# A change to a kernel

A Trainium2 kernel in raw Bass. Each change is traced through the code before it is run; then its result is given, and at the end why.

## The inputs

The reference program's inputs, by name, type and shape:

~~~text
x: float32 [16, 256, 256]
cond_1024: float32 [16, 256]
L0_cond_conv_b: float32 [256]
L0_cond_Wp: float32 [256, 128]
L0_cond_bp: float32 [128]
L0_cond_Ws: float32 [256, 64]
L0_cond_bs: float32 [64]
L0_cond_A_log: float32 [64]
L0_cond_dt_log: float32 [64]
L0_cond_Wo: float32 [64, 256]
L0_cond_bo: float32 [256]
L1_cond_Wx: float32 [256, 256]
L1_cond_Wh: float32 [256, 256]
L1_cond_b: float32 [256]
~~~

## The kernel

This version passes the check below.

~~~python
import concourse.bass as bass
from concourse import mybir
from contextlib import ExitStack
FP32 = mybir.dt.float32
ACT = mybir.ActivationFunctionType
ALU = mybir.AluOpType
SQUARE_SCALE = 0.5188665390014648
LOG1P = [(-0.042396362870931625, 0.8761447668075562), (-0.7386612892150879, 0.7267640233039856),
         (-1.2038626670837402, 0.11630015820264816), (0.5237411260604858, 0.29748833179473877)]
P = 128
B, T, D, N, TAPS = 16, 256, 256, 64, 16
Q = 32
W = 2 * Q
TILES = P // Q
BH = B // 2
STEPS = 16
BLOCKS = T // STEPS
HALVES = 2 * BLOCKS
COLS = STEPS * B
HCOLS = COLS // 2
JCOLS = STEPS * BH
GROUPS = [4, 4] + [2] * (BLOCKS - 2)
EARLY = 3
CHUNK = 4 * BH
CHUNKS = STEPS // 4
SLOT = JCOLS + CHUNK
OUT_RING = 4
V_TAPS, V_W4, V_BP, V_BS, V_LOGS, V_BO, V_B, V_CONVB, V_COLS = 0, 32, 64, 66, 67, 69, 71, 73, 75
WPS = 2 * N + N
TAPS_AT_FIRST = (0, 1, 2, 3, 3)
AHEAD = 3, 8
TAPS_AT = (8, 8, 9, 9, 10, 11, 11, 12, 13, 13, 14, 15), (0, 1, 3, 4)
def vector_taps(n):
    return [(s, h) for s in range(4 * GROUPS[n], TAPS) for h in range(2)]
def build(nc, xb, xp, x4, x4_first, vec, Wps, Wo, Wxh, out):
    ctx = ExitStack()
    with ctx:
        def sb(name, shape, dt=FP32):
            return ctx.enter_context(nc.sbuf_tensor(name, shape, dt))
        def sem(name):
            return ctx.enter_context(nc.semaphore(name))
        params = sb("params", [P, V_COLS])
        Wps_sb = sb("Wps_sb", [P, 2, WPS])
        Wo_sb = sb("Wo_sb", [P, 2, D])
        Wxh_sb = sb("Wxh_sb", [P, 2, 2, D])
        Wx_sb, Wh_sb = Wxh_sb[:, 0, :, :], Wxh_sb[:, 1, :, :]
        ident = sb("ident", [P, Q])
        diag = sb("diag", [P, 4, 2 * TILES, Q])
        zeros = sb("zeros", [P, P])
        b_cols = sb("b_cols", [P, 2, HCOLS])
        shifts = sb("shifts", [P, len(LOG1P)])
        warm = sb("warm", [P, len(LOG1P)])
        logs_abs = sb("logs_abs", [P, 2])
        logs_exp = sb("logs_exp", [P, 2])
        logs_sq = sb("logs_sq", [P, len(LOG1P), 2])
        logs_sp = sb("logs_sp", [P, 2])
        dt_A = sb("dt_A", [P, 1])
        decay = sb("decay", [P, 1])
        decays = sb("decays", [P, BH, STEPS + 1])
        bp2 = sb("bp2", [P, 2])
        x_sb = sb("x_sb", [P, 2, 2, T * BH])
        x_now = sb("x_now", [P, 2, 2, JCOLS])
        early4 = sb("early4", [P, 2, EARLY * CHUNKS, TILES, 2, CHUNK])
        slots4 = sb("slots4", [P, 2, TILES, 2, SLOT])
        conv_acc = sb("conv_acc", [P, 2, 2, JCOLS])
        conv = sb("conv", [P, 2, 2, JCOLS])
        z_abs = sb("z_abs", [P, P])
        z_relu = sb("z_relu", [P, P])
        z_exp = sb("z_exp", [P, P])
        z_sq = sb("z_sq", [P, len(LOG1P), P])
        z_log = sb("z_log", [P, P])
        z_tanh = sb("z_tanh", [P, P])
        state = sb("state", [P, BH, STEPS + 1])
        y = sb("y", [P, STEPS, BH])
        x1 = sb("x1", [P, 2, 2, HCOLS])
        h = sb("h", [P, 2, STEPS, B])
        out_sb = sb("out_sb", [P, OUT_RING, 2, HCOLS])
        BANK = 512
        psum = ctx.enter_context(nc.psum_tensor("psum", [P, 8 * BANK], FP32))
        banks = [psum[:, q * BANK:(q + 1) * BANK] for q in range(8)]
        rec_ps = [banks[0:2], banks[2:4]]
        conv_ps = [bank[:, 0:COLS].rearrange("p (j n) -> p j n", j=2) for bank in banks[4:6]]
        z_ps, x1_ps = banks[6:8]
        params_in, Wps_in, Wo_in, Wxh_in = [sem("in_" + n) for n in ("params", "Wps", "Wo", "Wxh")]
        x_early_in = [sem(f"x_early_in{n}") for n in range(4)]
        x_in = [sem(f"x_in{n}") for n in range(BLOCKS // 2)]
        x_now_in = sem("x_now_in")
        early_in = [[sem(f"early_in{n}{k}") for k in range(2)] for n in range(EARLY)]
        slot_in = sem("slot_in")
        quarter_in = sem("quarter_in")
        stored = [sem(f"stored{r}") for r in range(OUT_RING)]
        cleared = sem("cleared")
        warmed = sem("warmed")
        ident_ready = sem("ident_ready")
        shifts_ready = sem("shifts_ready")
        Wo_zeroed = sem("Wo_zeroed")
        diag_ready = sem("diag_ready")
        b_ready = sem("b_ready")
        bp_ps_ready = sem("bp_ps_ready")
        bp_ready = sem("bp_ready")
        u_ready = sem("u_ready")
        logs_act = sem("logs_act")
        consts = sem("consts")
        conv_summed = [sem(f"conv_summed{k}") for k in range(2)]
        conv_read = [sem(f"conv_read{k}") for k in range(2)]
        conv_step = [sem(f"conv_step{k}") for k in range(2)]
        conv_ready = [sem(f"conv_ready{k}") for k in range(2)]
        z_ready = sem("z_ready")
        abs_ready = sem("abs_ready")
        relu_ready = sem("relu_ready")
        exp_ready = sem("exp_ready")
        squares_ready = sem("squares_ready")
        tanh_ready = sem("tanh_ready")
        tail_step = sem("tail_step")
        carried = sem("carried")
        y_ready = sem("y_ready")
        output_ready = sem("output_ready")
        x1_ready = sem("x1_ready")
        prefilled = [sem(f"prefilled{p}") for p in range(2)]
        mm_ready = [sem(f"mm_ready{m}") for m in range(2)]
        h_ready = [sem(f"h_ready{m}") for m in range(2)]
        out_ready = sem("out_ready")
        block = ctx.enter_context(nc.Block())
        TAIL, SCANNED_IN = 16, 6
        F = len(LOG1P)
        CLEARED = 4
        def wait_steps(engine, n, s):
            engine.wait_ge(mm_ready[0], STEPS * n + s + 1)
        def wait_summed(engine, k, n):
            if n < 3:
                engine.wait_ge(conv_summed[k], n + 1)
            else:
                wait_steps(engine, n - 3, 6 if k else 4)
        def wait_projected(engine, n):
            if n < 2:
                engine.wait_ge(z_ready, n + 1)
            else:
                wait_steps(engine, n - 2, 13)
        def wait_outputs(engine, n):
            if n < 1:
                engine.wait_ge(output_ready, n + 1)
            else:
                wait_steps(engine, n - 1, 10)
        @block.sync
        def _(sp):
            def load_early(n, k):
                sp.dma_start(early4[:, k, n * CHUNKS:(n + 1) * CHUNKS, :, :, :].rearrange("p h c j n -> p (h c j n)"),
                             x4_first[n, :, k]).then_inc(early_in[n][k], 16)
            def load_early_half():
                sp.dma_start(early4[:, 1, 2:CHUNKS, :, :, :].rearrange("p h c j n -> p (h c j n)"),
                             x4_first[0, :, 1, 2 * TILES * 2 * CHUNK:]).then_inc(early_in[0][1], 16)
            def load_slots(n):
                if n > 3:
                    wait_summed(sp, 1, n - 1)
                sp.dma_start(slots4[:, :, :, :, :].rearrange("p k c j n -> p (k c j n)"),
                             x4[n].rearrange("p k n -> p (k n)")).then_inc(slot_in, 16)
            def load_quarter(n, i):
                k, c = i // 2, i % 2 * 2
                if i == 3:
                    sp.wait_ge(quarter_in, 16 * 3)
                sp.dma_start(slots4[:, k, c:c + 2, :, :].rearrange("p c j n -> p (c j n)"),
                             x4[n, :, k, c * 2 * SLOT:(c + 2) * 2 * SLOT]).then_inc(slot_in if i == 3 else quarter_in, 16)
            def load_x(p):
                sp.dma_start(x_sb[:, :, :, 2 * p * JCOLS:2 * (p + 1) * JCOLS],
                             xp[p].rearrange("p (k j n) -> p k j n", k=2, j=2)).then_inc(x_in[p], 16)
            def load_x_early(n):
                sp.dma_start(x_sb[:, :, :, n * JCOLS:(n + 1) * JCOLS],
                             xb[n].rearrange("p (k j n) -> p k j n", k=2, j=2)).then_inc(x_early_in[n], 16)
            def load_x_now(n):
                wait_projected(sp, n - 1)
                sp.dma_start(x_now[:, :, :, :].rearrange("p k j n -> p (k j n)"), xb[n]).then_inc(x_now_in, 16)
            def store(i):
                sp.wait_ge(out_ready, i + 1)
                sp.dma_start(out[i], out_sb[:, i % OUT_RING, :, :].rearrange("p k n -> p (k n)")
                             ).then_inc(stored[i % OUT_RING], 16)
            load_early(0, 0)
            load_early_half()
            load_x_early(0)
            load_early(1, 0)
            load_early(1, 1)
            load_early(2, 0)
            load_early(2, 1)
            load_x_early(1)
            load_x_early(2)
            sp.dma_start(Wxh_sb[:, :, :, :].rearrange("p w k n -> p (w k n)"), Wxh).then_inc(Wxh_in, 16)
            load_slots(3)
            load_x_early(3)
            for n in range(BLOCKS):
                if n >= 1:
                    store(2 * n - 1)
                if n == 0:
                    wait_summed(sp, 0, 3)
                    load_quarter(4, 0)
                    wait_summed(sp, 1, 3)
                    load_quarter(4, 1)
                elif n + 4 < BLOCKS:
                    load_slots(n + 4)
                if n + 4 == BLOCKS:
                    wait_summed(sp, 1, BLOCKS - 1)
                    sp.sem_inc(slot_in, 16 * 3)
                if n % 2 and (n + 5) // 2 < BLOCKS // 2:
                    load_x((n + 5) // 2)
                store(2 * n)
                if n == 0:
                    load_quarter(4, 2)
                    wait_outputs(sp, 1)
                    load_quarter(4, 3)
                if n + 3 < BLOCKS:
                    load_x_now(n + 3)
                if n == 0:
                    load_x(2)
                if n + 3 == BLOCKS:
                    wait_projected(sp, BLOCKS - 1)
                    sp.sem_inc(x_now_in, 16 * 2)
            store(HALVES - 1)
            for r in range(OUT_RING):
                sp.wait_ge(stored[r], 16 * (HALVES // OUT_RING))
        @block.gpsimd
        def _(pool):
            pool.memset(ident[:, :], 0.0).then_inc(ident_ready, 1)
            for i, (shift, _) in enumerate(LOG1P):
                pool.memset(shifts[:, i:i + 1], shift).then_inc(shifts_ready, 1)
            for q in range(TILES):
                pool.wait_ge(ident_ready, q + 1)
                pool.affine_select(out=ident[:, :], in_=ident[:, :], compare_op=ALU.not_equal, fill=1.0,
                                   base=-q * Q, pattern=[[-1, Q]], channel_multiplier=1).then_inc(ident_ready, 1)
            def add_h(i):
                r, part = i % OUT_RING, i % 2
                if i >= OUT_RING:
                    pool.wait_ge(stored[r], 16 * (i // OUT_RING))
                for m in range(2):
                    pool.wait_ge(h_ready[m], 1 + 8 * (i + 1))
                    ins = pool.tensor_tensor(out_sb[:, r, m, :].rearrange("p (j t b) -> p j t b", j=2, t=8),
                                             x1[:, part, m, :].rearrange("p (j t b) -> p j t b", j=2, t=8),
                                             h[:, m, part * 8:part * 8 + 8, :].rearrange("p t (j b) -> p j t b", j=2), ALU.add)
                ins.then_inc(out_ready, 1)
            def carry(n):
                pool.wait_ge(tail_step, TAIL * (n + 1))
                pool.tensor_copy(state[:, :, 0], state[:, :, STEPS]).then_inc(carried, 1)
            def copy_x_now():
                pool.wait_ge(x_early_in[2], 16)
                pool.tensor_copy(x_now[:, :, :, :], x_sb[:, :, :, 2 * JCOLS:3 * JCOLS]).then_inc(x_now_in, 16)
            carry(0)
            copy_x_now()
            for n in range(BLOCKS):
                if n + 1 < BLOCKS:
                    carry(n + 1)
                add_h(2 * n)
                if n + 1 < BLOCKS:
                    add_h(2 * n + 1)
        @block.scalar
        def _(act):
            act.dma_start(params[:, :], vec).then_inc(params_in, 16)
            act.dma_start(early4[:, 1, 0:2, :, :, :].rearrange("p h c j n -> p (h c j n)"),
                          x4_first[0, :, 1, 0:2 * TILES * 2 * CHUNK]).then_inc(early_in[0][1], 16)
            act.dma_start(Wps_sb[:, :, :].rearrange("p k n -> p (k n)"), Wps).then_inc(Wps_in, 16)
            act.wait_ge(shifts_ready, F)
            nc.scalar.activation(warm[:, :], shifts[:, :], ACT.Exp)
            for j in range(2):
                act.dma_start(Wo_sb[j * N:(j + 1) * N, j, :], Wo).then_inc(Wo_in, 16)
            def evacuate(n, k):
                act.wait_ge(conv_summed[k], n + 1)
                if n:
                    wait_projected(act, n - 1)
                nc.scalar.activation(conv[:, k, :, :], conv_ps[k], ACT.Copy).then_inc(conv_ready[k], 16)
            def absolutes(n):
                wait_projected(act, n)
                if n == 0:
                    act.wait_ge(bp_ready, 1)
                else:
                    act.wait_ge(y_ready, 16 * n)
                nc.scalar.activation(z_abs[:, :], z_ps[:, 0:P], ACT.Abs, bias=bp2[:, 0:1]).then_inc(abs_ready, 1)
            def exponential(n):
                act.wait_ge(abs_ready, n + 1)
                nc.scalar.activation(z_exp[:, :], z_abs[:, :], ACT.Exp, scale=-1.0).then_inc(exp_ready, 1)
            def square(n, i):
                if i == 0:
                    act.wait_ge(exp_ready, n + 1)
                nc.scalar.activation(z_sq[:, i, :], z_exp[:, :], ACT.Square, scale=SQUARE_SCALE,
                                     bias=shifts[:, i:i + 1]).then_inc(squares_ready, 1)
            def relus(n):
                nc.scalar.activation(z_relu[:, :], z_ps[:, 0:P], ACT.Relu, bias=bp2[:, 0:1]).then_inc(relu_ready, 1)
            def tanhs(n):
                nc.scalar.activation(z_tanh[:, :], z_ps[:, P:2 * P], ACT.Tanh, bias=bp2[:, 1:2]).then_inc(tanh_ready, 1)
            def prefill(m):
                nc.scalar.activation(rec_ps[0][m][:, 0:HCOLS], b_cols[:, m, :], ACT.Copy).then_inc(prefilled[0], 8)
            act.wait_ge(params_in, 16)
            logs = params[:, V_LOGS:V_LOGS + 2]
            nc.scalar.activation(logs_abs[:, :], logs, ACT.Abs).then_inc(logs_act, 1)
            for k in range(2):
                nc.scalar.activation(h[:, k, STEPS - 1, :], params[:, V_TAPS + k * TAPS:V_TAPS + (k + 1) * TAPS],
                                     ACT.Copy).then_inc(h_ready[k], 1)
            act.wait_ge(logs_act, 1)
            nc.scalar.activation(logs_exp[:, :], logs_abs[:, :], ACT.Exp, scale=-1.0).then_inc(logs_act, 1)
            act.wait_ge(logs_act, 2)
            for i in range(F):
                nc.scalar.activation(logs_sq[:, i, :], logs_exp[:, :], ACT.Square, scale=SQUARE_SCALE,
                                     bias=shifts[:, i:i + 1]).then_inc(logs_act, 1)
            evacuate(0, 0)
            evacuate(0, 1)
            absolutes(0)
            exponential(0)
            for i in range(F):
                square(0, i)
            relus(0)
            tanhs(0)
            act.wait_ge(warmed, 1)
            act.wait_ge(b_ready, 2)
            for m in range(2):
                prefill(m)
            evacuate(1, 0)
            evacuate(1, 1)
            absolutes(1)
            exponential(1)
            square(1, 0)
            def step(n, s, m):
                act.wait_ge(mm_ready[m], STEPS * n + s + 1)
                if s % 8 == 0 and m == 0 and n >= 1:
                    act.wait_ge(out_ready, 2 * n - 1 + s // 8)
                src = rec_ps[s // 8][m][:, 0:HCOLS].rearrange("p (j t b) -> p j t b", j=2, t=8)[:, :, s % 8, :]
                nc.scalar.activation(h[:, m, s, :].rearrange("p (j b) -> p j b", j=2), src, ACT.Tanh).then_inc(h_ready[m], 1)
            for n in range(BLOCKS):
                for s in range(STEPS):
                    step(n, s, 0)
                    step(n, s, 1)
                    if n + 1 < BLOCKS:
                        if s < 3:
                            square(n + 1, s + 1)
                        if s == 3:
                            relus(n + 1)
                        if s == 4:
                            tanhs(n + 1)
                        if s in (8, 9):
                            prefill(s - 8)
                    if n + 2 < BLOCKS:
                        if s == 13:
                            absolutes(n + 2)
                        if s == 14:
                            exponential(n + 2)
                        if s == 15:
                            square(n + 2, 0)
        @block.tensor
        def _(pe):
            def conv_early(n, k):
                pe.wait_ge(early_in[n][k], 16 * (2 if n == 0 and k == 1 else 1))
                if n == 1:
                    pe.wait_ge(conv_ready[k], 16)
                to = conv_ps[k] if n < 2 else rec_ps[1][k][:, 0:COLS].rearrange("p (j n) -> p j n", j=2)
                to = to.rearrange("p j (h n) -> p h j n", n=CHUNK)
                for g in range(GROUPS[n]):
                    if n == 0 and g % 2 == 0:
                        pe.wait_ge(diag_ready, 2 * k + g // 2 + 1)
                    lo = max(0, g - n * CHUNKS)
                    first = n * CHUNKS - g
                    for q in range(TILES):
                        last = nc.tensor.matmul(to[q * Q:(q + 1) * Q, lo:], diag[:, g, k * TILES + q, :],
                                                early4[:, k, first + lo:first + CHUNKS, q, :, :],
                                                start=g == 0, stop=g == GROUPS[n] - 1, skip_group_check=True)
                last.then_inc(conv_summed[k], 1)
            def conv_group(to, src, k, g):
                first = CHUNK * (1 - g)
                for q in range(TILES):
                    last = nc.tensor.matmul(to[q * Q:(q + 1) * Q], diag[:, g, k * TILES + q, :],
                                            src[:, k, q, :, first:first + JCOLS],
                                            start=g == 0, stop=g == 1, skip_group_check=True)
                return last
            def project(f, k, w=Q):
                for c in range(P // w):
                    at = f * N + c * w % N
                    last = nc.tensor.matmul(z_ps[c * w:(c + 1) * w, f * P:(f + 1) * P].rearrange("p (b t) -> p t b", b=BH),
                                            Wps_sb[:, k, at:at + w],
                                            conv[:, k, c * w // N, :].rearrange("p (t b) -> p t b", b=BH),
                                            start=k == 0, stop=k == 1, skip_group_check=True)
                return last
            def inputs(src, k, w=Q, to=z_ps):
                for c in range(P // w):
                    at = 2 * N + c * w % N
                    last = nc.tensor.matmul(to[c * w:(c + 1) * w, 2 * P:3 * P].rearrange("p (b t) -> p t b", b=BH),
                                            Wps_sb[:, k, at:at + w],
                                            src[:, k, c * w // N, :].rearrange("p (t b) -> p t b", b=BH),
                                            start=k == 0, stop=k == 1, skip_group_check=True)
                return last
            def outputs(m, w=Q):
                to = x1_ps.rearrange("p (m j n) -> p m j n", m=2, j=2)
                for j in range(2):
                    for c in range(P // w):
                        at = m * P + c * w
                        last = nc.tensor.matmul(to[c * w:(c + 1) * w, m, j, :], Wo_sb[:, j, at:at + w],
                                                y[:, :, :].rearrange("p t b -> p (t b)"),
                                                start=True, stop=True, skip_group_check=True)
                return last
            def drive(part, i, w=Q):
                m, k = i // 2, i % 2
                for q in range(P // w):
                    at = m * P + q * w
                    nc.tensor.matmul(rec_ps[part][m][q * w:(q + 1) * w, 0:HCOLS], Wx_sb[:, k, at:at + w],
                                     x1[:, part, k, :], start=False, stop=False, skip_group_check=True)
            def step(s, m, k):
                to = rec_ps[s // 8][m][:, 0:HCOLS].rearrange("p (j t b) -> p j t b", j=2, t=8)[:, :, s % 8, :]
                before = h[:, k, (s - 1) % STEPS, :].rearrange("p (j b) -> p j b", j=2)
                for q in range(TILES):
                    at = m * P + q * Q
                    last = nc.tensor.matmul(to[q * Q:(q + 1) * Q], Wh_sb[:, k, at:at + Q], before,
                                            start=False, stop=k == 1, skip_group_check=True)
                if k == 1:
                    last.then_inc(mm_ready[m], 1)
            pe.wait_ge(cleared, 1)
            for i in range(5):
                last = nc.tensor.matmul(rec_ps[0][i % 2][:, 0:2 * P].rearrange("p (a n) -> p a n", a=2), zeros[:, :],
                                        zeros[:, :].unsqueeze(1).broadcast_to([P, 2, P]),
                                        start=True, stop=True, skip_group_check=True)
            last.then_inc(warmed, 1)
            conv_early(0, 0)
            conv_early(0, 1)
            pe.wait_ge(Wps_in, 16)
            pe.wait_ge(params_in, 16)
            for f in range(2):
                for k in range(2):
                    for c in range(2):
                        last = nc.tensor.matmul(x1_ps[c * W:(c + 1) * W, f:f + 1], Wps_sb[:, k, f * N:(f + 1) * N],
                                                params[:, V_CONVB + k:V_CONVB + k + 1], start=k == 0, stop=k == 1,
                                                skip_group_check=True)
            last.then_inc(bp_ps_ready, 1)
            for k in range(2):
                pe.wait_ge(conv_ready[k], 16)
                project(0, k, W)
            for k in range(2):
                last = project(1, k, W)
            last.then_inc(z_ready, 1)
            pe.wait_ge(x_early_in[0], 16)
            pe.wait_ge(bp_ready, 1)
            for k in range(2):
                last = inputs(x_sb[:, :, :, 0:JCOLS], k, W, x1_ps)
            last.then_inc(u_ready, 1)
            conv_early(1, 0)
            conv_early(1, 1)
            conv_early(2, 0)
            conv_early(2, 1)
            pe.wait_ge(y_ready, 16)
            pe.wait_ge(Wo_in, 32)
            pe.wait_ge(Wo_zeroed, 2)
            pe.wait_ge(bp_ready, 1)
            outputs(0, P)
            outputs(1, P).then_inc(output_ready, 1)
            pe.wait_ge(x_early_in[1], 16)
            for k in range(2):
                inputs(x_sb[:, :, :, JCOLS:2 * JCOLS], k, W)
            for k in range(2):
                pe.wait_ge(conv_ready[k], 16 * 2)
                project(0, k, W)
            for k in range(2):
                last = project(1, k, W)
            last.then_inc(z_ready, 1)
            pe.wait_ge(Wxh_in, 16)
            pe.wait_ge(prefilled[0], 16)
            pe.wait_ge(x1_ready, 8)
            for i in range(4):
                drive(0, i, P)
            with pe.Fori(0, BLOCKS) as n:
                for s in range(STEPS):
                    pe.wait_ge(h_ready[0], n * 16 + (s + 1))
                    step(s, 0, 0)
                    pe.wait_ge(h_ready[1], n * 16 + (s + 1))
                    step(s, 0, 1)
                    step(s, 1, 0)
                    step(s, 1, 1)
                    if s == 0:
                        pe.wait_ge(conv_read[1], n * 16 + 16)
                    if s == 2:
                        pe.wait_ge(slot_in, n * 16 + 16)
                    if s in (2, 3, 4, 5):
                        conv_group(conv_ps[s // 2 - 1], slots4, s // 2 - 1, s % 2)
                    if s == 4:
                        pe.wait_ge(x_now_in, n * 16 + 16)
                    if s == 6:
                        pe.wait_ge(x1_ready, n * 16 + 16)
                        drive(1, 0)
                        drive(1, 1)
                    if s == 7:
                        drive(1, 2)
                        drive(1, 3)
                        pe.wait_ge(y_ready, n * 16 + 32)
                    if s in (8, 9):
                        outputs(s - 8)
                    if s == 10:
                        inputs(x_now[:, :, :, :], 0)
                        inputs(x_now[:, :, :, :], 1)
                    if s in (11, 12):
                        project(s - 11, 0)
                        project(s - 11, 1)
                    if s == 13:
                        pe.wait_ge(x1_ready, n * 16 + 24)
                        drive(0, 0)
                    if s == 14:
                        drive(0, 1)
                        drive(0, 2)
                    if s == 15:
                        drive(0, 3)
        @block.vector
        def _(dve):
            nc.vector.memset(zeros[:, :], 0.0).then_inc(cleared, 1)
            nc.vector.memset(decays[:, :, 1:], 1.0).then_inc(cleared, 1)
            nc.vector.memset(decays[:, :, 0], 0.0).then_inc(cleared, 1)
            nc.vector.memset(state[:, :, 0], 0.0).then_inc(cleared, 1)
            nc.vector.memset(Wo_sb[N:P, 0, :], 0.0).then_inc(Wo_zeroed, 1)
            nc.vector.memset(Wo_sb[0:N, 1, :], 0.0).then_inc(Wo_zeroed, 1)
            dve.wait_ge(params_in, 16)
            dve.wait_ge(ident_ready, 1 + TILES)
            w4 = params[:, V_W4:V_W4 + 32].rearrange("p (g c) -> p g c", g=4)
            for k in range(2):
                tiles = slice(k * TILES, (k + 1) * TILES)
                for g in (0, 2):
                    nc.vector.tensor_tensor(diag[:, g:g + 2, tiles, :],
                                            ident[:, :].unsqueeze(1).unsqueeze(1).broadcast_to([P, 2, TILES, Q]),
                                            w4[:, g:g + 2, tiles].unsqueeze(3).broadcast_to([P, 2, TILES, Q]), ALU.mult
                                            ).then_inc(diag_ready, 1)
            dve.wait_ge(cleared, 1)
            for m in range(2):
                nc.vector.tensor_scalar(b_cols[:, m, :], zeros[:, :], params[:, V_B + m:V_B + m + 1], None,
                                        ALU.add).then_inc(b_ready, 1)
            def prefill(n):
                if n == 0:
                    dve.wait_ge(b_ready, 2)
                for m in range(2):
                    if n:
                        dve.wait_ge(h_ready[m], STEPS * n + 1)
                    else:
                        dve.wait_ge(conv_read[m], 16)
                    nc.vector.tensor_copy(rec_ps[1][m][:, 0:HCOLS], b_cols[:, m, :]).then_inc(prefilled[1], 8)
            def set_up(i):
                if i:
                    dve.wait_ge(consts, i)
                if i < F:
                    dve.wait_ge(logs_act, i + 3)
                    so_far = logs_sp if i else logs_exp
                    ins = nc.vector.scalar_tensor_tensor(out=logs_sp[:, :], in0=logs_sq[:, i, :], scalar=LOG1P[i][1],
                                                         in1=so_far[:, :], op0=ALU.add, op1=ALU.mult)
                elif i == F:
                    ins = nc.vector.scalar_tensor_tensor(out=logs_sp[:, :], in0=params[:, V_LOGS:V_LOGS + 2], scalar=0.0,
                                                         in1=logs_sp[:, :], op0=ALU.max, op1=ALU.add)
                elif i == F + 1:
                    ins = nc.vector.tensor_tensor(dt_A[:, :], logs_sp[:, 0:1], logs_sp[:, 1:2], ALU.mult)
                elif i == F + 2:
                    ins = nc.vector.tensor_scalar(decay[:, :], dt_A[:, :], -1.0, 1.0, ALU.mult, ALU.add)
                else:
                    ins = nc.vector.tensor_scalar(decays[:, :, :], decays[:, :, :], decay[:, :], None, ALU.mult)
                ins.then_inc(consts, 1)
            SET_UP = F + 4
            def factor(n, i):
                dve.wait_ge(squares_ready, F * n + i + 1)
                if i:
                    dve.wait_ge(tail_step, TAIL * n + i)
                so_far = z_log if i else z_exp
                nc.vector.scalar_tensor_tensor(out=z_log[:, :], in0=z_sq[:, i, :], scalar=LOG1P[i][1],
                                               in1=so_far[:, :], op0=ALU.add, op1=ALU.mult).then_inc(tail_step, 1)
            def softplus(n):
                dve.wait_ge(relu_ready, n + 1)
                dve.wait_ge(tail_step, TAIL * n + 4)
                nc.vector.tensor_tensor(z_log[:, :], z_log[:, :], z_relu[:, :], ALU.add).then_inc(tail_step, 1)
            def scan_in(n):
                dve.wait_ge(tail_step, TAIL * n + 5)
                dve.wait_ge(tanh_ready, n + 1)
                if n:
                    dve.wait_ge(carried, n)
                    dve.wait_ge(y_ready, 16 * n)
                else:
                    dve.wait_ge(u_ready, 1)
                nc.vector.scalar_tensor_tensor(out=state[:, :, 1:],
                                               in0=(z_ps if n else x1_ps)[:, 2 * P:3 * P].rearrange("p (b t) -> p b t", b=BH),
                                               scalar=params[:, V_BS:V_BS + 1],
                                               in1=z_log[:, :].rearrange("p (b t) -> p b t", b=BH),
                                               op0=ALU.add, op1=ALU.mult).then_inc(tail_step, 1)
            def scan(n):
                span = state[:, :, :].rearrange("p b t -> p (b t)")
                dve.wait_ge(tail_step, TAIL * n + SCANNED_IN)
                if n == 0:
                    dve.wait_ge(consts, SET_UP)
                    dve.wait_ge(cleared, CLEARED)
                nc.vector.tensor_tensor_scan(span, decays[:, :, :].rearrange("p b t -> p (b t)"), span, 0.0, ALU.mult,
                                             ALU.add).then_inc(tail_step, TAIL - SCANNED_IN)
            def scan_out(n):
                dve.wait_ge(tail_step, TAIL * (n + 1))
                if n:
                    wait_outputs(dve, n - 1)
                nc.vector.scalar_tensor_tensor(out=y[:, :, :].rearrange("p t b -> p b t"),
                                               in0=z_tanh[:, :].rearrange("p (b t) -> p b t", b=BH),
                                               scalar=logs_sp[:, 1:2], in1=state[:, :, 1:],
                                               op0=ALU.mult, op1=ALU.mult).then_inc(y_ready, 16)
            def residual(i, m):
                n, part = i // 2, i % 2
                if m == 0:
                    wait_outputs(dve, n)
                    dve.wait_ge(x_in[n // 2] if n > 3 else x_early_in[n], 16)
                    if i >= 2:
                        dve.wait_ge(out_ready, i - 1)
                first = (STEPS * n + 8 * part) * BH
                to = x1_ps.rearrange("p (m j n) -> p m j n", m=2, j=2)[:, m, :, part * HCOLS // 2:(part + 1) * HCOLS // 2]
                nc.vector.scalar_tensor_tensor(out=x1[:, part, m, :].rearrange("p (j n) -> p j n", j=2), in0=to,
                                               scalar=params[:, V_BO + m:V_BO + m + 1],
                                               in1=x_sb[:, m, :, first:first + 8 * BH],
                                               op0=ALU.add, op1=ALU.add).then_inc(x1_ready, 4)
            def taps_before(n):
                return sum(TAPS - 4 * GROUPS[a] - 2 for a in range(2, n))
            def tap(n, i):
                s, k = vector_taps(n)[i]
                link, last = s - 4 * GROUPS[n], s == TAPS - 1
                if i == 0:
                    dve.wait_ge(x_in[n // 2] if n > 3 else x_early_in[n], 16)
                if link == 0:
                    wait_summed(dve, k, n)
                    dve.wait_ge(conv_ready[k], 16 * n)
                elif link == 1:
                    dve.wait_ge(conv_read[k], 16 * (n - 1))
                else:
                    dve.wait_ge(conv_step[k], taps_before(n) + link - 1)
                if last:
                    wait_projected(dve, n - 1)
                first = n * JCOLS - s * BH
                if link:
                    so_far = conv_acc[:, k, :, :]
                elif n == 2:
                    so_far = rec_ps[1][k][:, 0:COLS].rearrange("p (j n) -> p j n", j=2)
                else:
                    so_far = conv_ps[k]
                at = V_TAPS + k * TAPS + TAPS - 1 - s
                ins = nc.vector.scalar_tensor_tensor(out=(conv if last else conv_acc)[:, k, :, :],
                                                     in0=x_sb[:, k, :, first:first + JCOLS], scalar=params[:, at:at + 1],
                                                     in1=so_far, op0=ALU.mult, op1=ALU.add)
                if link == 0:
                    ins.then_inc(conv_read[k], 16)
                elif last:
                    ins.then_inc(conv_ready[k], 16)
                else:
                    ins.then_inc(conv_step[k], 1)
            def add_last_half():
                i = HALVES - 1
                r = i % OUT_RING
                dve.wait_ge(stored[r], 16 * (i // OUT_RING))
                dve.wait_ge(out_ready, i)
                for first, until in ((0, 7), (7, 8)):
                    for m in range(2):
                        dve.wait_ge(h_ready[m], 1 + 8 * i + until)
                        ins = nc.vector.tensor_tensor(
                            out_sb[:, r, m, :].rearrange("p (j t b) -> p j t b", j=2, t=8)[:, :, first:until, :],
                            x1[:, 1, m, :].rearrange("p (j t b) -> p j t b", j=2, t=8)[:, :, first:until, :],
                            h[:, m, 8 + first:8 + until, :].rearrange("p t (j b) -> p j t b", j=2), ALU.add)
                ins.then_inc(out_ready, 1)
            for i in range(SET_UP):
                set_up(i)
            dve.wait_ge(bp_ps_ready, 1)
            nc.vector.tensor_tensor(bp2[:, :], x1_ps[:, 0:2], params[:, V_BP:V_BP + 2], ALU.add).then_inc(bp_ready, 1)
            for i in range(F):
                factor(0, i)
            softplus(0)
            scan_in(0)
            scan(0)
            scan_out(0)
            for i in range(AHEAD[0]):
                tap(2, i)
            residual(0, 0)
            residual(0, 1)
            for i in range(AHEAD[1]):
                tap(2, AHEAD[0] + i)
            for n in range(BLOCKS):
                for s in range(STEPS):
                    if s == 0:
                        prefill(n)
                    if n + 1 < BLOCKS and s < 4:
                        factor(n + 1, s)
                    if s == 2:
                        residual(2 * n + 1, 0)
                        residual(2 * n + 1, 1)
                    if n == 0:
                        for i in range(len(TAPS_AT_FIRST)):
                            if TAPS_AT_FIRST[i] == s:
                                tap(2, sum(AHEAD) + i)
                    elif n + 2 < BLOCKS:
                        for i in range(len(TAPS_AT[1])):
                            if TAPS_AT[1][i] == s:
                                tap(n + 2, len(TAPS_AT[0]) + i)
                    if n + 1 < BLOCKS:
                        if s == 4:
                            softplus(n + 1)
                        if s == 5:
                            scan_in(n + 1)
                            scan(n + 1)
                        if s == 6:
                            scan_out(n + 1)
                        if s == 10:
                            residual(2 * n + 2, 0)
                            residual(2 * n + 2, 1)
                    if n + 3 < BLOCKS:
                        for i in range(len(TAPS_AT[0])):
                            if TAPS_AT[0][i] == s:
                                tap(n + 3, i)
                    if n + 3 == BLOCKS and s == 8:
                        dve.wait_ge(conv_ready[1], 16 * BLOCKS)
                        dve.sem_inc(conv_read[1], 16 * 2)
                    if n + 2 == BLOCKS and s == 7:
                        dve.wait_ge(y_ready, 16 * BLOCKS)
                        dve.sem_inc(y_ready, 16)
                    if n + 1 == BLOCKS and s == STEPS - 1:
                        add_last_half()
                    if n + 1 == BLOCKS and s == 3:
                        dve.wait_ge(x1_ready, 8 * HALVES)
                        dve.sem_inc(x1_ready, 8)
def kernel(x, cond_1024, L0_cond_conv_b, L0_cond_Wp, L0_cond_bp, L0_cond_Ws, L0_cond_bs, L0_cond_A_log,
           L0_cond_dt_log, L0_cond_Wo, L0_cond_bo, L1_cond_Wx, L1_cond_Wh, L1_cond_b):
    import numpy as np
    import concourse.bacc as bacc
    from concourse.bass_utils import run_bass_kernel_spmd
    f32 = np.float32
    xt = np.asarray(x).transpose(2, 0, 1).reshape(D, 2, BH, T).transpose(0, 1, 3, 2)
    xb = xt.reshape(2, P, 2, BLOCKS, JCOLS).transpose(3, 1, 0, 2, 4).reshape(BLOCKS, P, 2 * 2 * JCOLS)
    ahead = 7
    padded = np.concatenate([np.zeros((D, 2, ahead, BH), f32), xt], axis=2).reshape(2, TILES, Q, 2, -1)
    x4 = np.zeros((BLOCKS, P, 2, TILES, 2, SLOT), f32)
    for n in range(BLOCKS):
        for q in range(4):
            first = (STEPS * n + ahead - 4 - (3 - q)) * BH
            x4[n, q * Q:(q + 1) * Q] = padded[:, :, :, :, first:first + SLOT].transpose(2, 0, 1, 3, 4)
    x4_first = x4[:EARLY, :, :, :, :, CHUNK:].reshape(EARLY, P, 2, TILES, 2, CHUNKS, CHUNK)
    x4_first = x4_first.transpose(0, 1, 2, 5, 3, 4, 6).reshape(EARLY, P, 2, -1)
    x4 = x4.reshape(BLOCKS, P, 2, -1)
    def halves(w):
        w = np.asarray(w)
        return w.reshape(2, P, -1).transpose(1, 0, 2)
    def twice(v):
        return np.tile(np.asarray(v), 2)
    cond = np.asarray(cond_1024)
    vec = np.zeros((P, V_COLS), f32)
    vec[:, V_TAPS:V_TAPS + 32] = halves(cond.T).reshape(P, 32)
    by_tile = cond.reshape(TAPS, 2 * TILES, Q)
    for q in range(4):
        for g in range(4):
            vec[q * Q:(q + 1) * Q, V_W4 + g * 8:V_W4 + (g + 1) * 8] = by_tile[TAPS - 1 - (4 * g + 3 - q)].T
    vec[:, V_BP] = twice(L0_cond_bp[:N])
    vec[:, V_BP + 1] = twice(L0_cond_bp[N:])
    vec[:, V_BS] = twice(L0_cond_bs)
    vec[:, V_LOGS] = twice(L0_cond_A_log)
    vec[:, V_LOGS + 1] = twice(L0_cond_dt_log)
    for first, v in ((V_BO, L0_cond_bo), (V_B, L1_cond_b), (V_CONVB, L0_cond_conv_b)):
        vec[:, first:first + 2] = np.asarray(v).reshape(2, P).T
    xp = xt.reshape(2, P, 2, BLOCKS // 2, 2 * JCOLS).transpose(3, 1, 0, 2, 4).reshape(BLOCKS // 2, P, -1)
    given = dict(xb=xb, xp=xp, x4=x4, x4_first=x4_first, vec=vec, Wo=L0_cond_Wo,
                 Wps=np.concatenate([halves(L0_cond_Wp), halves(L0_cond_Ws)], axis=2).reshape(P, -1),
                 Wxh=np.stack([halves(L1_cond_Wx), halves(L1_cond_Wh)], axis=1).reshape(P, -1))
    nc = bacc.Bacc("TRN2", target_bir_lowering=False, num_devices=1)
    arrays, args = {}, {}
    for name, a in given.items():
        a = np.ascontiguousarray(a, dtype=f32)
        arrays[f"in_{name}"] = a
        args[name] = nc.dram_tensor(f"in_{name}", a.shape, FP32, kind="ExternalInput").ap()
    args["out"] = nc.dram_tensor("out_dram", (HALVES, P, 2 * HCOLS), FP32, kind="ExternalOutput").ap()
    build(nc, **args)
    r = run_bass_kernel_spmd(nc, [arrays], core_ids=[0])
    got = r.results[0]["out_dram"].reshape(HALVES, P, 2, 2, 8, BH)
    return np.ascontiguousarray(got.transpose(3, 5, 0, 4, 2, 1).reshape(B, T, D))
~~~

## The check

Each version is built for the chip and then run in the instruction-level simulator with its race detector on. The run must end, and the outputs must be finite and agree with the reference within bounds. A version can fail by a data race, a semaphore race, a deadlock, NaN or inf, wrong values, a read of memory that it has not written, or a refusal by the build. The simulator fills memory that was never written with NaN and refuses most reads of bytes that still belong to an earlier tile. The race detector takes semaphore waits and drains, with what follows from them, as order. Queue order serves between TensorE's matmuls and transposes, except in the row-tile case below; on another engine it does not order a compute instruction's write after an earlier compute instruction's read, whatever the distance. It also counts as data races, when nothing orders them, two engines on one PSUM bank and 32-partition quadrant, reads included; two matmuls from different row tiles of one tiling mode into one bank and quadrant; and two Pool instructions in which different Q7 cores both read or both write the same 16 partitions, the cores being counted from each operand's start partition. A wait on an engine's compute instruction covers its earlier compute instructions. Most reads of SBUF or PSUM bytes last written under another tensor's name are refused, padding included.

## Change 1, to the kernel above

~~~diff
--- before.py
+++ after.py
@@ -41,7 +41,7 @@
             return ctx.enter_context(nc.semaphore(name))
         params = sb("params", [P, V_COLS])
         Wps_sb = sb("Wps_sb", [P, 2, WPS])
-        Wo_sb = sb("Wo_sb", [P, 2, D])
+        Wo_sb = sb("Wo_sb", [P, D])
         Wxh_sb = sb("Wxh_sb", [P, 2, 2, D])
         Wx_sb, Wh_sb = Wxh_sb[:, 0, :, :], Wxh_sb[:, 1, :, :]
         ident = sb("ident", [P, Q])
@@ -71,7 +71,7 @@
         z_log = sb("z_log", [P, P])
         z_tanh = sb("z_tanh", [P, P])
         state = sb("state", [P, BH, STEPS + 1])
-        y = sb("y", [P, STEPS, BH])
+        y = sb("y", [P, 2, STEPS, BH])
         x1 = sb("x1", [P, 2, 2, HCOLS])
         h = sb("h", [P, 2, STEPS, B])
         out_sb = sb("out_sb", [P, OUT_RING, 2, HCOLS])
@@ -93,7 +93,7 @@
         warmed = sem("warmed")
         ident_ready = sem("ident_ready")
         shifts_ready = sem("shifts_ready")
-        Wo_zeroed = sem("Wo_zeroed")
+        y_zeroed = sem("y_zeroed")
         diag_ready = sem("diag_ready")
         b_ready = sem("b_ready")
         bp_ps_ready = sem("bp_ps_ready")
@@ -118,12 +118,14 @@
         x1_ready = sem("x1_ready")
         prefilled = [sem(f"prefilled{p}") for p in range(2)]
         mm_ready = [sem(f"mm_ready{m}") for m in range(2)]
-        h_ready = [sem(f"h_ready{m}") for m in range(2)]
+        h_ready = [[sem(f"h_ready{m}_{s}") for s in range(STEPS)] for m in range(2)]
         out_ready = sem("out_ready")
         block = ctx.enter_context(nc.Block())
         TAIL, SCANNED_IN = 16, 6
         F = len(LOG1P)
         CLEARED = 4
+        def wait_h(engine, m, n, s):
+            engine.wait_ge(h_ready[m][s], n + 1 + (s == STEPS - 1))
         def wait_steps(engine, n, s):
             engine.wait_ge(mm_ready[0], STEPS * n + s + 1)
         def wait_summed(engine, k, n):
@@ -229,21 +231,33 @@
                 if i >= OUT_RING:
                     pool.wait_ge(stored[r], 16 * (i // OUT_RING))
                 for m in range(2):
-                    pool.wait_ge(h_ready[m], 1 + 8 * (i + 1))
+                    wait_h(pool, m, i // 2, part * 8 + 7)
                     ins = pool.tensor_tensor(out_sb[:, r, m, :].rearrange("p (j t b) -> p j t b", j=2, t=8),
                                              x1[:, part, m, :].rearrange("p (j t b) -> p j t b", j=2, t=8),
                                              h[:, m, part * 8:part * 8 + 8, :].rearrange("p t (j b) -> p j t b", j=2), ALU.add)
                 ins.then_inc(out_ready, 1)
+            def gate_second(n):
+                pool.wait_ge(tail_step, TAIL * (n + 1))
+                if n:
+                    wait_outputs(pool, n - 1)
+                pool.wait_ge(tanh_ready, n + 1)
+                pool.wait_ge(y_zeroed, 2)
+                pool.scalar_tensor_tensor(out=y[N:P, 1, :, :].rearrange("p t b -> p b t"),
+                                          in0=z_tanh[N:P, :].rearrange("p (b t) -> p b t", b=BH),
+                                          scalar=logs_sp[N:P, 1:2], in1=state[N:P, :, 1:],
+                                          op0=ALU.mult, op1=ALU.mult).then_inc(y_ready, 8)
             def carry(n):
                 pool.wait_ge(tail_step, TAIL * (n + 1))
                 pool.tensor_copy(state[:, :, 0], state[:, :, STEPS]).then_inc(carried, 1)
             def copy_x_now():
                 pool.wait_ge(x_early_in[2], 16)
                 pool.tensor_copy(x_now[:, :, :, :], x_sb[:, :, :, 2 * JCOLS:3 * JCOLS]).then_inc(x_now_in, 16)
+            gate_second(0)
             carry(0)
             copy_x_now()
             for n in range(BLOCKS):
                 if n + 1 < BLOCKS:
+                    gate_second(n + 1)
                     carry(n + 1)
                 add_h(2 * n)
                 if n + 1 < BLOCKS:
@@ -257,7 +271,7 @@
             act.wait_ge(shifts_ready, F)
             nc.scalar.activation(warm[:, :], shifts[:, :], ACT.Exp)
             for j in range(2):
-                act.dma_start(Wo_sb[j * N:(j + 1) * N, j, :], Wo).then_inc(Wo_in, 16)
+                act.dma_start(Wo_sb[j * N:(j + 1) * N, :], Wo).then_inc(Wo_in, 16)
             def evacuate(n, k):
                 act.wait_ge(conv_summed[k], n + 1)
                 if n:
@@ -289,7 +303,7 @@
             nc.scalar.activation(logs_abs[:, :], logs, ACT.Abs).then_inc(logs_act, 1)
             for k in range(2):
                 nc.scalar.activation(h[:, k, STEPS - 1, :], params[:, V_TAPS + k * TAPS:V_TAPS + (k + 1) * TAPS],
-                                     ACT.Copy).then_inc(h_ready[k], 1)
+                                     ACT.Copy).then_inc(h_ready[k][STEPS - 1], 1)
             act.wait_ge(logs_act, 1)
             nc.scalar.activation(logs_exp[:, :], logs_abs[:, :], ACT.Exp, scale=-1.0).then_inc(logs_act, 1)
             act.wait_ge(logs_act, 2)
@@ -318,7 +332,7 @@
                 if s % 8 == 0 and m == 0 and n >= 1:
                     act.wait_ge(out_ready, 2 * n - 1 + s // 8)
                 src = rec_ps[s // 8][m][:, 0:HCOLS].rearrange("p (j t b) -> p j t b", j=2, t=8)[:, :, s % 8, :]
-                nc.scalar.activation(h[:, m, s, :].rearrange("p (j b) -> p j b", j=2), src, ACT.Tanh).then_inc(h_ready[m], 1)
+                nc.scalar.activation(h[:, m, s, :].rearrange("p (j b) -> p j b", j=2), src, ACT.Tanh).then_inc(h_ready[m][s], 1)
             for n in range(BLOCKS):
                 for s in range(STEPS):
                     step(n, s, 0)
@@ -381,13 +395,11 @@
                                             start=k == 0, stop=k == 1, skip_group_check=True)
                 return last
             def outputs(m, w=Q):
-                to = x1_ps.rearrange("p (m j n) -> p m j n", m=2, j=2)
-                for j in range(2):
-                    for c in range(P // w):
-                        at = m * P + c * w
-                        last = nc.tensor.matmul(to[c * w:(c + 1) * w, m, j, :], Wo_sb[:, j, at:at + w],
-                                                y[:, :, :].rearrange("p t b -> p (t b)"),
-                                                start=True, stop=True, skip_group_check=True)
+                for c in range(P // w):
+                    at = m * P + c * w
+                    last = nc.tensor.matmul(x1_ps[c * w:(c + 1) * w, m * COLS:(m + 1) * COLS], Wo_sb[:, at:at + w],
+                                            y[:, :, :, :].rearrange("p j t b -> p (j t b)"),
+                                            start=True, stop=True, skip_group_check=True)
                 return last
             def drive(part, i, w=Q):
                 m, k = i // 2, i % 2
@@ -438,7 +450,7 @@
             conv_early(2, 1)
             pe.wait_ge(y_ready, 16)
             pe.wait_ge(Wo_in, 32)
-            pe.wait_ge(Wo_zeroed, 2)
+            pe.wait_ge(y_zeroed, 2)
             pe.wait_ge(bp_ready, 1)
             outputs(0, P)
             outputs(1, P).then_inc(output_ready, 1)
@@ -457,10 +469,11 @@
             for i in range(4):
                 drive(0, i, P)
             with pe.Fori(0, BLOCKS) as n:
+                turn = n + 1
                 for s in range(STEPS):
-                    pe.wait_ge(h_ready[0], n * 16 + (s + 1))
+                    pe.wait_ge(h_ready[0][(s - 1) % STEPS], turn)
                     step(s, 0, 0)
-                    pe.wait_ge(h_ready[1], n * 16 + (s + 1))
+                    pe.wait_ge(h_ready[1][(s - 1) % STEPS], turn)
                     step(s, 0, 1)
                     step(s, 1, 0)
                     step(s, 1, 1)
@@ -502,8 +515,8 @@
             nc.vector.memset(decays[:, :, 1:], 1.0).then_inc(cleared, 1)
             nc.vector.memset(decays[:, :, 0], 0.0).then_inc(cleared, 1)
             nc.vector.memset(state[:, :, 0], 0.0).then_inc(cleared, 1)
-            nc.vector.memset(Wo_sb[N:P, 0, :], 0.0).then_inc(Wo_zeroed, 1)
-            nc.vector.memset(Wo_sb[0:N, 1, :], 0.0).then_inc(Wo_zeroed, 1)
+            nc.vector.memset(y[N:P, 0, :, :], 0.0).then_inc(y_zeroed, 1)
+            nc.vector.memset(y[0:N, 1, :, :], 0.0).then_inc(y_zeroed, 1)
             dve.wait_ge(params_in, 16)
             dve.wait_ge(ident_ready, 1 + TILES)
             w4 = params[:, V_W4:V_W4 + 32].rearrange("p (g c) -> p g c", g=4)
@@ -523,7 +536,7 @@
                     dve.wait_ge(b_ready, 2)
                 for m in range(2):
                     if n:
-                        dve.wait_ge(h_ready[m], STEPS * n + 1)
+                        wait_h(dve, m, n - 1, STEPS - 1)
                     else:
                         dve.wait_ge(conv_read[m], 16)
                     nc.vector.tensor_copy(rec_ps[1][m][:, 0:HCOLS], b_cols[:, m, :]).then_inc(prefilled[1], 8)
@@ -582,10 +595,10 @@
                 dve.wait_ge(tail_step, TAIL * (n + 1))
                 if n:
                     wait_outputs(dve, n - 1)
-                nc.vector.scalar_tensor_tensor(out=y[:, :, :].rearrange("p t b -> p b t"),
-                                               in0=z_tanh[:, :].rearrange("p (b t) -> p b t", b=BH),
-                                               scalar=logs_sp[:, 1:2], in1=state[:, :, 1:],
-                                               op0=ALU.mult, op1=ALU.mult).then_inc(y_ready, 16)
+                nc.vector.scalar_tensor_tensor(out=y[0:N, 0, :, :].rearrange("p t b -> p b t"),
+                                               in0=z_tanh[0:N, :].rearrange("p (b t) -> p b t", b=BH),
+                                               scalar=logs_sp[0:N, 1:2], in1=state[0:N, :, 1:],
+                                               op0=ALU.mult, op1=ALU.mult).then_inc(y_ready, 8)
             def residual(i, m):
                 n, part = i // 2, i % 2
                 if m == 0:
@@ -639,7 +652,7 @@
                 dve.wait_ge(out_ready, i)
                 for first, until in ((0, 7), (7, 8)):
                     for m in range(2):
-                        dve.wait_ge(h_ready[m], 1 + 8 * i + until)
+                        wait_h(dve, m, BLOCKS - 1, 7 + until)
                         ins = nc.vector.tensor_tensor(
                             out_sb[:, r, m, :].rearrange("p (j t b) -> p j t b", j=2, t=8)[:, :, first:until, :],
                             x1[:, 1, m, :].rearrange("p (j t b) -> p j t b", j=2, t=8)[:, :, first:until, :],
~~~

### Trace

1. Hunks in order.
- `Wo_sb` goes from [P, 2, D] to [P, D], and `y` from [P, STEPS, BH] to [P, 2, STEPS, BH].
- `Wo_zeroed` becomes `y_zeroed`. `h_ready` becomes 2 × 16 semaphores, with the new helper `wait_h`.
- Pool: `add_h` waits through `wait_h`. The new `gate_second` writes `y[N:P, 1]` from `z_tanh`, `logs_sp` and `state`, and adds 8 to `y_ready`. It is placed before each `carry`.
- ScalarE: the Wo DMAs lose their j index, and the h increments go to per-step semaphores.
- TensorE: `outputs` does one matmul of 256 columns per tile. The waits move to `y_zeroed` and the per-step `h_ready`, with `turn = n + 1`.
- VectorE: the memsets move to `y`. `prefill` and `add_last_half` use `wait_h`. `scan_out` covers partitions 0-63 only and adds 8.

2. Is there space, and are there enough semaphores? `Wo_sb` shrinks by 1024 bytes per partition and `y` grows by 512. The semaphores come to about 97 in the kernel, against the 256 on the core, of which some are reserved. Neither is a problem.

3. Do the per-step `h_ready` counts agree with the old ones? `h_ready[m][15]` gets 1 from the seed copy, then 1 per block; the other fifteen get 1 per block.
- TensorE at n=0, s=0 waits for `[15] >= 1`, which is the seed. At n=0, s=1 it waits for `[0] >= 1`. At n=7, s=0 it waits for `[15] >= 8`: seed plus blocks 0-6. At n=15, s=15 it waits for `[14] >= 16`.
- `wait_h(dve, m, n - 1, 15)` gives n + 1, meaning block n-1's last step, as `STEPS * n + 1` did.
- In `add_last_half`, `7 + until` is 14 then 15, with values 16 and 17. The old 256 and 257 named the same instructions.
- `add_h(2n)` waits for step 7 of block n and `add_h(2n+1)` for step 15. A wait on one ScalarE instruction covers its earlier ones, so all eight steps are covered.

4. Are the values of `outputs` right? The rhs is `y` as (j t b), 256 columns with K = 128. Columns 0-127 hold y[0:64, 0] above zeros, and columns 128-255 hold zeros above y[64:128, 1]. `Wo_sb` carries Wo in both partition halves, so each j gets Wo times its own half. The destination `m * COLS` has the layout (m j n) that `residual` reads. 256 fp32 columns at offset 0 or 256 stay inside one 2 KiB bank. The arithmetic is the same as before.

5. Who writes all bytes of `y` before the first read? The memsets cover [64:128, 0] and [0:64, 1], and TensorE waits `y_zeroed` 2. The other two quarters come from `scan_out(0)` and `gate_second(0)`, 8 + 8 = 16, which `pe.wait_ge(y_ready, 16)` requires.

6. Can two VectorE increments of 8 meet a wait meant for one of each? For `scan_out(1)` to run, `scan_in(1)` must have passed `y_ready >= 16`, so Pool's first 8 is in. Likewise `gate_second(1)` waits for tail_step 32, which follows `scan_in(1)`. In a middle trip, n=7, `scan_in(7)` waits for 112 = 7 × 16, both halves. At the end `y_ready >= 256` precedes the `sem_inc` of 16, and TensorE's final wait is 15 × 16 + 32 = 272. The threshold always has one meaning.

7. Are the inputs of `gate_second` safe against overwriting? ScalarE's `tanhs(n+1)` comes after `absolutes(n+1)`, which waits `y_ready >= 16(n+1)` and so covers Pool's read of `z_tanh`. `scan_in(n+1)` has the same wait before it rewrites `state[:, :, 1:]`. `logs_sp` is final before `scan(0)`, because `scan(0)` waits `consts` SET_UP. The write to `y` waits `wait_outputs(pool, n - 1)`: for n=2 that is mm_ready of block 0, step 10, after the outputs of steps 8 and 9.

8. Does Pool's order make a cycle? `gate_second(n+1)` needs the scan at block n, s=5, the tanh at s=4, and outputs from block n-1. `carry(n+1)` already needed that scan before `add_h(2n)`. No further stage is demanded, so there is no cycle.

9. Is the new Pool instruction legal? All its operands are in SBUF and all start at partition 64, and it has a [P, 1] scalar. The Trainium skill does not say whether Pool takes this three-operand form. Nothing printed rules it out, though a refusal remains possible.

10. How do the Q7 cores divide it beside its neighbour? The operands of `gate_second(0)` start at partition 64. Counted from the start partition, core 0 takes 64-79, core 1 takes 80-95, core 2 takes 96-111 and core 3 takes 112-127. Next comes `carry(0)`: `pool.tensor_copy(state[:, :, 0], state[:, :, STEPS])` over all 128 partitions. There, core 4 takes 64-79, and so on to core 7 for 112-127. Both instructions read `state` in partitions 64-127, even the same bytes in column 16, through different cores. Both also write in those partitions: `y` from cores 0-3 and `state[:, :, 0]` from cores 4-7.

11. Does a wait separate them? `carry(0)` waits only `tail_step >= 16`, raised by VectorE's scan, which `gate_second(0)` has already passed. No Pool wait on `y_ready` stands between them. The Trainium skill's GPSIMD reference, in its section on instruction dispatch, says consecutive Pool instructions are no barrier between Q7 cores; it asks for a wait on the producer's semaphore. The check names exactly this pair as a data race. The same pair recurs in every block: `gate_second(n+1)`, then `carry(n+1)`.

12. Are the later neighbours ordered? `copy_x_now` waits only `x_early_in[2]`, so it too is unordered with `gate_second(0)` and uses full-width cores. `gate_second(1)` waits on `output_ready`, which implies the first gate finished. Its tail_step wait also implies that `carry(0)` finished, through `carried`. So the exposure is forward, from each gate to its `carry`.

13. Weighing. Counts, values, space and deadlock order hold. The pair `gate_second(0)` / `carry(0)` has different Q7 cores reading and writing partitions 64-127 with no ordering wait, on every schedule. A build refusal of the Pool form would come first, but nothing shown supports it. The forecast is a data race between those two Pool instructions.

Verdict before the run: it fails with a data race (chance of passing: 7 in 100).

### Result

The version was refused by the build.

~~~text
ValueError: I-224: Engine Pool is invalid for TensorScalarPtr instruction. Must be DVE. A scalar_tensor_tensor runs only on the Vector engine (DVE), and the compiler refuses the program. Use nc.vector.scalar_tensor_tensor
  line 768, in kernel: build(nc, **args)
  line 220, in build: @block.gpsimd
  line 255, in _: gate_second(0)
  line 245, in gate_second: pool.scalar_tensor_tensor(out=y[N:P, 1, :, :].rearrange("p t b -> p b t"),
~~~

## Trying a fix

The build refuses `gate_second(0)`, called in the Pool block: `pool.scalar_tensor_tensor` becomes the TensorScalarPtr instruction I-224, which the error allows only on DVE. The change set it off by moving half of `scan_out` to Pool. Step 9 left that form open. Steps 10 and 11 name a second fault behind it: starting at partition 64, the gate uses cores 0-3 where `carry` uses cores 4-7. A repair can form the same product from `tensor_tensor`, which `add_h` already runs on Pool, with a wait between its two parts. Exchanging the halves also lets Pool start at partition 0, so its cores match `carry`, `copy_x_now` and `add_h`. Adding only a wait before `carry` would leave `copy_x_now` unordered with the next gate. Moving both halves to VectorE would discard the sharing.

~~~diff
--- before.py
+++ after.py
@@ -95,4 +95,5 @@
         shifts_ready = sem("shifts_ready")
         y_zeroed = sem("y_zeroed")
+        y_scaled = sem("y_scaled")
         diag_ready = sem("diag_ready")
         b_ready = sem("b_ready")
@@ -237,5 +238,5 @@
                                              h[:, m, part * 8:part * 8 + 8, :].rearrange("p t (j b) -> p j t b", j=2), ALU.add)
                 ins.then_inc(out_ready, 1)
-            def gate_second(n):
+            def gate_first(n):
                 pool.wait_ge(tail_step, TAIL * (n + 1))
                 if n:
@@ -243,8 +244,10 @@
                 pool.wait_ge(tanh_ready, n + 1)
                 pool.wait_ge(y_zeroed, 2)
-                pool.scalar_tensor_tensor(out=y[N:P, 1, :, :].rearrange("p t b -> p b t"),
-                                          in0=z_tanh[N:P, :].rearrange("p (b t) -> p b t", b=BH),
-                                          scalar=logs_sp[N:P, 1:2], in1=state[N:P, :, 1:],
-                                          op0=ALU.mult, op1=ALU.mult).then_inc(y_ready, 8)
+                half = y[0:N, 0, :, :].rearrange("p t b -> p b t")
+                pool.tensor_tensor(half, z_tanh[0:N, :].rearrange("p (b t) -> p b t", b=BH),
+                                   logs_sp[0:N, 1:2].unsqueeze(2).broadcast_to([N, BH, STEPS]),
+                                   ALU.mult).then_inc(y_scaled, 1)
+                pool.wait_ge(y_scaled, n + 1)
+                pool.tensor_tensor(half, half, state[0:N, :, 1:], ALU.mult).then_inc(y_ready, 8)
             def carry(n):
                 pool.wait_ge(tail_step, TAIL * (n + 1))
@@ -253,10 +256,10 @@
                 pool.wait_ge(x_early_in[2], 16)
                 pool.tensor_copy(x_now[:, :, :, :], x_sb[:, :, :, 2 * JCOLS:3 * JCOLS]).then_inc(x_now_in, 16)
-            gate_second(0)
+            gate_first(0)
             carry(0)
             copy_x_now()
             for n in range(BLOCKS):
                 if n + 1 < BLOCKS:
-                    gate_second(n + 1)
+                    gate_first(n + 1)
                     carry(n + 1)
                 add_h(2 * n)
@@ -596,7 +599,7 @@
                 if n:
                     wait_outputs(dve, n - 1)
-                nc.vector.scalar_tensor_tensor(out=y[0:N, 0, :, :].rearrange("p t b -> p b t"),
-                                               in0=z_tanh[0:N, :].rearrange("p (b t) -> p b t", b=BH),
-                                               scalar=logs_sp[0:N, 1:2], in1=state[0:N, :, 1:],
+                nc.vector.scalar_tensor_tensor(out=y[N:P, 1, :, :].rearrange("p t b -> p b t"),
+                                               in0=z_tanh[N:P, :].rearrange("p (b t) -> p b t", b=BH),
+                                               scalar=logs_sp[N:P, 1:2], in1=state[N:P, :, 1:],
                                                op0=ALU.mult, op1=ALU.mult).then_inc(y_ready, 8)
             def residual(i, m):
~~~

The refused form is gone, the product keeps its order of multiplication, and every Pool operand now starts at partition 0, so neighbouring Pool instructions give each partition to the same core. `y_scaled` orders the in-place second product, and only that product adds Pool's 8 to `y_ready`, so the counts hold. The new risks are the broadcast of the `[N, 1]` slice of `logs_sp` and a further fault that the refusal hid. Neither seems likely, so a pass is expected. Chance of passing: 80 in 100.

The patched version passed the check.

The pass confirms that Pool accepts two `tensor_tensor` products with the broadcast `logs_sp` slice, and that `y_scaled` orders them; the patched version was not run on a chip. It cures the refusal and keeps the split. It gives up the fused Pool instruction for two with a wait between them. No run tested the exchange of halves alone, so its need rests on the code. No other printed Pool call has the refused form.

## Why change 1 failed

The rule comes from the message: `scalar_tensor_tensor` exists on VectorE only. It is applied while the Pool block is traced, so no order of semaphores or data is examined, and the operands' memory and start partitions play no part. Before the change, `scan_out` issued the whole product through `nc.vector.scalar_tensor_tensor`, and Pool had no such call.

The trace in hindsight. Step 9 went wrong. It passed over `pool.scalar_tensor_tensor(out=y[N:P, 1, :, :]...` with "Nothing printed rules it out". The printed passing kernel gives Pool's compute work only to `memset`, `affine_select`, `tensor_tensor` and `tensor_copy`, and keeps every `scalar_tensor_tensor` on `nc.vector`. That hints at the limit without proving it. Step 13 said rightly that a refusal would come first, but it judged one unsupported and forecast the race.

Steps 10 and 11 count the cores correctly: from start 64, cores 0-3 serve partitions 64-127 in `gate_second(0)`, and cores 4-7 serve them in `carry(0)`. No run shows that race, because the refused version never ran. The patched version does not have it: its `gate_first` works on `[0:N]`, where both instructions give partitions 0-63 to cores 0-3.

Step 12 says that `gate_second(1)`'s wait on tail_step implies that `carry(0)` finished; that holds, through `carried` in `scan_in(1)`. Its summary, that the exposure runs only from each gate to its `carry`, is too narrow. It leaves out the `copy_x_now` pair that the step itself names. It also leaves out `add_h(2n)`, which follows `gate_second(n+1)` over all 128 partitions and waits for step 7 of block n, while TensorE waits for that gate's `y_ready` only after the matmuls of that step. Nor is the exposure only forward: no wait orders `gate_second(1)` after `copy_x_now`, which reads and writes partitions 64-127 through other cores.

To carry over. When a change moves an instruction to another engine, check first that the instruction exists there: the build allows `scalar_tensor_tensor` only on DVE. If work moved to Pool is split by partitions, also compare the start partition with that of Pool's neighbouring instructions.
